# A change to a kernel

A Trainium2 kernel in raw Bass. Each change is traced through the code before it is run; then its result is given, and at the end why.

## The inputs

From the reference program:

~~~python
kernel_name = 'mk_seq_preln_d2_jaxref_r4_d2b7ec'
~~~

The reference program's inputs, by name, type and shape:

~~~text
L0_attn_x: float32 [4, 1024, 256]
L0_attn_wq_c: float32 [256]
L0_attn_wq_b: float32 [256]
L0_attn_wk_c: float32 [256]
L0_attn_wk_b: float32 [256]
L0_attn_wv_c: float32 [256]
L0_attn_wv_b: float32 [256]
L0_attn_wo_c: float32 [256]
L0_attn_wo_b: float32 [256]
L0_ffn_gate_W: float32 [8, 256]
L0_ffn_W_gate: float32 [8, 1024, 256]
L0_ffn_W_up: float32 [8, 1024, 256]
L0_ffn_W_down: float32 [8, 256, 1024]
L1_attn_w_in: float32 [256, 768]
L1_attn_w_gate: float32 [256, 512]
L1_attn_b_gate: float32 [512]
L1_attn_amplitudes: float32 [16, 21]
L1_attn_sharpness: float32 [16, 21]
L1_attn_offsets: float32 [16, 21]
L1_ffn_weight_fp8: float32 [256, 256]
L1_ffn_bias: float32 [256]
L1_ffn_input_scale: float32 [1]
L1_ffn_weight_scale: float32 [1]
~~~

## The kernel

This version passes the check below. Parts that the changes do not touch are left out, as marked.

~~~python
import numpy as np
from contextlib import ExitStack
from itertools import chain
import concourse.bass as bass
from concourse import mybir
FP32 = mybir.dt.float32
BF16 = mybir.dt.bfloat16
FP32R = mybir.dt.float32r
I32 = mybir.dt.int32
ALU = mybir.AluOpType
ACT = mybir.ActivationFunctionType
AX = mybir.AxisListType
P = 128
B, S, D = 4, 1024, 256
N = B * S
NT = N // P
BT = S // P
DC = D // P
H, HD = 16, 16
GH = 4
NG = H // GH
VW = HD + 1
EXPERTS, F = 8, 1024
# ... lines 24 to 26 left out
MOE_TILES = 2 * NT + EXPERTS - 1
SCORE_SCALE = HD ** -0.5
HALF = 512
PARTS = 2
Q_SLOTS = (0, 0, 1)
K_SLOTS = (0, 1, 0)
PAIR = 2
HEAD_ROWS = P // PAIR
SLOT_AT = 2
# ... lines 36 to 40 left out
DMA = 16
class Steps:
    def __init__(self, sem):
        self.sem, self.n = sem, 0
    def of(self, instruction):
        instruction.then_inc(self.sem, 1)
        self.n += 1
        return self.n
class Slots:
    def __init__(self, n, order, emptied, base=None):
        self.n, self.order, self.emptied = n, list(order), emptied
        self.at, self.value, count = {}, {}, dict(base or {})
        for i, job in enumerate(self.order):
            count[job[0]] = count.get(job[0], 0) + 1
            self.at[job], self.value[job] = i, count[job[0]]
    def slot(self, job):
        return self.at[job] % self.n
    def wait_empty(self, e, job):
        if self.at[job] >= self.n:
            before = self.order[self.at[job] - self.n]
            e.wait_ge(self.emptied[before[0]], self.value[before])
# ... lines 62 to 68 left out
class Machine:
    ENGINES = 5
    def __init__(self, nc, ctx):
        self.nc, self.ctx = nc, ctx
        self.keep = Arena(nc)
        self.psum = ctx.enter_context(nc.psum_tensor("psum", [P, 8 * HALF], FP32))[:, :]
        self.met = self.sem("met")
        self.dve = Steps(self.sem("dve_steps"))
# ... lines 77 to 83 stand in the diff
        return self.psum[:, slot * S:(slot + 1) * S]
    def meet(self, e, name):
# ... lines 86 to 94 stand in the diff
    return bass.AP(tensor=ap.tensor, offset=ap.offset, ap=[*[list(a) for a in ap.ap], [0, n]])
def repeat(ap, n):
    a = [list(x) for x in ap.ap]
    return bass.AP(tensor=ap.tensor, offset=ap.offset, ap=[a[0], [0, n], *a[1:]])
def alternate(*programs):
    running = list(programs)
    while running:
        running = [p for p in running if next(p, running) is not running]
# ... lines 103 to 107 left out
        sb = m.keep
# ... lines 109 to 114 left out
        m.before, m.zeros = sb("before", [P, P]), sb("zeros", [P, P])
# ... lines 116 to 135 left out
        sem = m.sem
# ... lines 137 to 143 left out
        self.turned, self.x_high, self.x_low = sem("p_turned"), sem("p_x_high"), sem("p_x_low")
        self.qk_full, self.high, self.squared = sem("p_qk_full"), sem("p_high"), sem("p_squared")
        self.low = sem("p_low")
        self.norm_full = sem("p_norm_full")
        self.v_full, self.v_out = sem("p_v_full"), sem("p_v_out")
class Project:
    HALVES, T, W, X = 2 * B, BT // 2, S // 2, 4
    PRODUCTS = ((0, 0), (1, 0), (0, 1))
    def __init__(self, m, signals, layer, v):
        self.m, self.s, self.layer, self.v = m, signals, layer, v
        self.before = layer * self.HALVES
    def prepare(self, sb, raw, weights, biases, parts, x_dram, combine=None):
        layer, T, W = self.layer, self.T, self.W
        n = f"L{layer}_"
        self.weights, self.biases, self.raw = weights, biases, raw
        self.parts = parts.rearrange("o i b (c p) t -> o i b p c t", p=P)
# ... lines 160 to 162 left out
        self.xn = sb(n + "xn", [P, 2, T, D])
# ... lines 164 to 166 left out
        self.stats, self.mv = sb(n + "stats", [P, T, 6]), sb(n + "mv", [P, 2, T, 2])
# ... lines 168 to 175 left out
        order = [("turn", 0)]
# ... lines 177 to 181 left out
        self.ring = Slots(3, order, {"turn": self.s.x_low, "qk": self.s.low, "v": self.s.v_out},
                          {"turn": self.before, "qk": 2 * self.before, "v": self.before})
# ... lines 184 to 218 left out
    def fetch(self, e, n):
# ... lines 220 to 241 left out
    def wait_weights(self, e):
        e.wait_ge(self.s.w_in, (9 if self.layer else 6) * DMA)
    def pe(self, e):
        self.turn_pe(e, 0)
        for n in range(self.HALVES):
# ... lines 247 to 253 left out
            tiles = self.v_pe(e, n)
# ... lines 255 to 260 left out
    def turn_pe(self, e, n):
        ps = self.m.wide(self.ring.slot(("turn", n)))
# ... lines 263 to 269 left out
    def qk_pe(self, e, n, op):
        job = ("qk", n, op)
        ps = self.m.wide(self.ring.slot(job))
# ... lines 273 to 275 left out
        last = (DC - 1, self.PRODUCTS[-1])
        for c in range(DC):
            for k in range(DC):
                for i, j in self.PRODUCTS:
                    mm = e.matmul(ps[:, c * self.W:(c + 1) * self.W],
# ... lines 281 to 285 left out
        ps = self.m.wide(self.ring.slot(("v", n)))
        self.ring.wait_empty(e, ("v", n))
        e.wait_ge(self.s.w_low, 3 * self.layer + 3)
        last = (DC - 1, self.PRODUCTS[-1])
# ... lines 290 to 341 left out
        ps = self.m.wide(self.ring.slot(("turn", n)))
# ... lines 343 to 349 left out
        ps, high = self.chunks(self.m.wide(self.ring.slot(("qk", n, op)))), self.split[0][:, op, :, :]
# ... lines 351 to 367 left out
    def v_act(self, e, n):
        ps = self.m.wide(self.ring.slot(("v", n)))
# ... lines 370 to 372 left out
    def dve(self, e):
        pieces = chain(*(self.normalise(e, n) for n in range(self.HALVES)))
# ... lines 375 to 398 left out
        steps, x = self.m.dve, self.x[:, n % self.X, :, :]
# ... lines 400 to 430 left out
    def turn_dve(self, e, n):
        ps = self.chunks(self.m.wide(self.ring.slot(("turn", n))))
# ... lines 433 to 435 left out
    def low_dve(self, e, n, op):
        ps = self.chunks(self.m.wide(self.ring.slot(("qk", n, op))))
        high, low = (self.split[i][:, op, :, :] for i in range(2))
        e.wait_ge(self.s.high, self.unit(n, op) + 1)
        if self.biases is None:
            split = e.tensor_tensor(low.bitcast(FP32R), ps, high, ALU.subtract)
        else:
            for c in range(DC):
                split = e.scalar_tensor_tensor(out=low[:, c, :].bitcast(FP32R), in0=ps[:, c, :],
# ... lines 445 to 447 left out
    def v_dve(self, e, n):
        ps = self.m.wide(self.ring.slot(("v", n)))
# ... lines 450 to 454 left out
    def norm_max(self, e, j):
        tiles = slice(j * NT // 2, (j + 1) * NT // 2)
# ... lines 457 to 462 left out
        steps = self.m.pool
# ... lines 464 to 469 left out
        steps, s = self.m.pool, n % 2
# ... lines 471 to 480 left out
class Bound:
    BANK = 4
    def __init__(self, m):
        sem = m.sem
        self.m = m
        self.by_dve, self.by_pe, self.root = (sem(f"b_{x}") for x in ("by_dve", "by_pe", "root"))
        at = self.BANK * HALF
        self.turned, self.row = m.psum[0:H, at:at + 4 * P], m.psum[0:1, at + HALF:at + HALF + H]
        self.shift = m.psum[:, at + HALF + 4 * H:at + HALF + 4 * H + 1]
    def dve(self, e, project, tables, table_range):
        m, s, steps, layer = self.m, self.m.bound, self.m.dve, project.layer
# ... lines 492 to 520 left out
    def pe(self, e, project, tables, beside):
        m, s, layer = self.m, self.m.bound, project.layer
        e.wait_ge(project.s.low, project.unit(project.HALVES - 1, 1) + 1)
# ... lines 524 to 538 left out
        s, steps = self.m.bound, self.m.act
# ... lines 540 to 542 left out
        e.activation(s[0:1, 10:11], s[0:1, 9:10], ACT.Exp, scale=0.5).then_inc(self.root, 1)
# ... lines 544 to 549 stand in the diff
        self.x_src = t["x"].rearrange("(u t p) d -> u p t d", p=P, t=self.T)
        self.x1_dst = x1_dram.rearrange("(p u t) d -> u p t d", p=P, t=self.T)
        self.rows_dst = rows_dram.rearrange("(p u t) d -> u p t d", p=P, t=self.T)
# ... lines 553 to 558 stand in the diff
        self.x1_out, self.rows_out = sem("c_x1_out"), sem("c_rows_out")
        self.emptied = {"wo": self.wo_out, "xn": self.xn_out, "logit": self.logit_out}
    def allocate(self, sb):
# ... lines 562 to 567 stand in the diff
        self.root, self.power = sb("c_root", [P, 2, T]), sb("c_power", [P, T])
# ... lines 569 to 580 stand in the diff
            yield [("rows", u, t)] + ([("store_rows", u)] if t == self.T - 1 else [])
    def logits(self, u):
        if u >= self.BY_PE:
            for t in range(self.T):
                yield [("xn", u, t)]
            for j in range(self.T // 2):
                yield [("logit", u, j)]
        else:
            for t in range(self.T):
# ... lines 590 to 597 stand in the diff
                         (self.gate[:, :, :], self.t["gate"].rearrange("(c p) n -> p c n", p=P)),
                         (self.gate_rows[:, :, :], across(self.t["gate_rows"], P))):
            e.dma_start(dst, src).then_inc(self.w_in, DMA)
    def wait_weights(self, e):
        e.wait_ge(self.w_in, 4 * DMA)
    def wait_stored(self, e):
        e.wait_ge(self.x1_out, DMA * self.UNITS)
        e.wait_ge(self.rows_out, DMA * self.UNITS)
    def sync(self, e, job):
        kind, u = job[0], job[1]
# ... lines 608 to 617 stand in the diff
        elif kind == "store_rows":
# ... lines 619 to 622 left out
    def pool_begin(self, e):
# ... lines 624 to 632 stand in the diff
                            ALU.add).then_inc(self.x_biased, 1)
        elif kind == "root":
# ... lines 635 to 637 left out
                e.wait_ge(self.normed, self.T * (u - 1))
# ... lines 639 to 644 stand in the diff
            return
# ... lines 646 to 661 stand in the diff
            e.wait_ge(self.normed, self.T * u + t + 1)
            for c in range(DC):
                tr = e.transpose(ps[:, c * P:(c + 1) * P], self.xn1[:, u % 2, t, c * P:(c + 1) * P],
                                 self.m.ident[:, :])
            tr.then_inc(self.xn_full, 1)
        elif kind == "logit":
            j = job[2]
            e.wait_ge(self.xn_out, self.T * (u - self.BY_PE) + 2 * (j + 1))
            for i in range(2):
                at = (2 * j + i) * P
                for k in range(DC):
                    mm = e.matmul(ps[:, i * EXPERTS:(i + 1) * EXPERTS], self.xnT[:, u % 2, k, at:at + P],
                                  self.gate[:, k, :], start=(k == 0), stop=(k == DC - 1))
            mm.then_inc(self.logit_full, 1)
    def dve(self, e, job, slots):
# ... lines 677 to 693 stand in the diff
        elif kind == "rows":
# ... lines 695 to 699 left out
            e.tensor_scalar(self.xn1[:, s, t, :], self.x1[:, s, t, :], self.mv[:, s, t, 0:1], self.root[:, s, t:t + 1],
                            ALU.subtract, ALU.mult).then_inc(self.normed, 1)
# ... lines 702 to 717 left out
    def act(self, e, job, slots):
        kind, u = job[0], job[1]
        if kind == "xn":
            t = job[2]
            e.wait_ge(self.xn_full, self.T * (u - self.BY_PE) + t + 1)
# ... lines 723 to 733 left out
class QueriesKeys:
# ... lines 735 to 741 left out
    def fill(self, e):
        for side in range(PAIR):
            rows = slice(side * HEAD_ROWS, side * HEAD_ROWS + SLOT_AT)
            for dst, value in ((self.ka, self.m.ones), (self.qa, self.m.zeros)):
                e.dma_start(dst[rows, :, :, :].rearrange("r s i (n c) -> r (s i n) c", c=P),
                            repeat(value[rows, :], 2 * PAIR * BT)).then_inc(self.made, DMA)
# ... lines 748 to 750 left out
        for op, slots, dst in ((0, Q_SLOTS, self.qa), (1, K_SLOTS, self.ka)):
# ... lines 752 to 757 left out
    def rows(self, side):
        at = side * HEAD_ROWS
        return slice(at, at + SLOT_AT + len(Q_SLOTS) * HD)
class Attention:
# ... lines 762 to 770 left out
    def __init__(self, m, layer, v, qk, tables, omT, order, close=None):
        self.v, self.qk = v, qk
        sem, n = m.sem, f"a{layer}_"
        self.m, self.layer, self.tables, self.omT, self.order, self.close = m, layer, tables, omT, order, close
# ... lines 775 to 777 left out
        self.moved = [sem(f"{n}moved{i}") for i in range(2)]
        if tables is not None:
            self.turned = sem(n + "turned")
# ... lines 781 to 784 left out
        self.lag = 2 if tables is None else 3
        self.plan()
    def plan(self):
# ... lines 788 to 794 stand in the diff
                          for i, (kind, emptied) in enumerate((("score0", self.biased[0]), ("score1", self.exped[1])))]
    def buffer(self, w):
        if self.tables is None:
            return self.m.wide(self.ring.slot(w))
        i = int(w[0] == "score1")
        return self.m.wide(i + self.rings[i].slot(w))
    def wait_empty(self, e, w):
# ... lines 802 to 834 stand in the diff
                    if half == 0 and kt == 0 and at:
                        work.append(("load", at + 1))
                        if at <= 2:
# ... lines 838 to 847 stand in the diff
        for part in close.logits(u - 1):
            work += part
        for t, part in enumerate(rows):
            work += part + [("xn", u, t)]
            if t >= 2 and t % 2 == 0:
# ... lines 853 to 858 stand in the diff
               (1, 1): ("divide", 1, 1), (1, 5): ("back", 1, 0), (0, 1): ("back", 2, 1)}
        def products():
            work.append(("pv", *behind.pop(0)))
        for at in range(len(self.order)):
            for half in range(2):
                for kt in range(BT):
                    for pair in range(PAIR):
                        work.append((f"score{pair}", at, half, kt))
                    if len(behind) >= self.lag:
                        products()
                    if (half, kt) in out:
                        kind, groups, which = out[half, kt]
# ... lines 871 to 878 left out
        self.work = work + [("square", last, 1), ("own", last, 1), ("back", last, 1)]
# ... lines 880 to 902 left out
    def outputs(self, at, half):
        bank = 6 + (2 * at + half) % 2
        return self.m.psum[:, bank * HALF:(bank + 1) * HALF]
# ... lines 906 to 959 left out
        return (self.tables is not None and (half, kt) in self.BY_POOL and (at > 0 or half > 0)
                and (at, half, kt) != (len(self.order) - 1, 1, BT - 1))
# ... lines 962 to 968 left out
    def pe(self, e):
        for w in self.work:
            if w[0] in ("score0", "score1"):
# ... lines 972 to 977 stand in the diff
        n = len(self.order) * 2 * BT
        e.wait_ge(self.biased[0], n)
# ... lines 980 to 985 stand in the diff
        ps = self.buffer(w)
# ... lines 987 to 992 left out
        for side in range(PAIR):
            rows = self.qk.rows(side)
            mm = e.matmul(ps[:, side * HALF:(side + 1) * HALF],
# ... lines 996 to 998 left out
        mm.then_inc(self.scored, 1)
    def products_pe(self, e, at, half, kt):
        g, b = self.order[at]
        O = self.outputs(at, half)
        n = self.eighth(at, half, kt)
        e.wait_ge(self.exped[0], n + 1)
# ... lines 1005 to 1010 stand in the diff
                          self.probs_of(n, i // PAIR)[:, side * HALF:(side + 1) * HALF], start=(kt == 0),
                          stop=(kt == BT - 1))
# ... lines 1013 to 1043 left out
    def wait_products(self, e, at, half):
        e.wait_ge(self.pv_done, self.eighth(at, half, BT - 1) + 1)
    def skip_shift(self, e, which):
        e.drain().then_inc(self.m.shifted[which], self.SHIFTED[which])
# ... lines 1048 to 1052 left out
    def copy_rows(self, e):
        self.qk.wait_made(e)
        for which in range(PAIR):
            e.wait_ge(self.m.shifted[which], self.SHIFTED[which] * (self.layer + 1))
        for side in range(PAIR):
            rows = self.qk.qa[side * HEAD_ROWS:side * HEAD_ROWS + 1, :, :, :]
            e.dma_start(rows[:, 1, :, :], rows[:, 0, :, :]).then_inc(self.m.shifted[2], DMA)
    def dve(self, e):
        steps = self.m.dve
# ... lines 1062 to 1064 left out
        for w in self.work:
            if w[0] == "score0" and self.tables is not None:
# ... lines 1067 to 1073 left out
                e.scalar_tensor_tensor(
                    out=self.probs_of(n, 0).rearrange("p (h q) -> p h q", h=PAIR),
                    in0=self.buffer(w).rearrange("p (h q) -> p h q", h=PAIR), scalar=SCORE_SCALE,
                    in1=self.bias_of(*w[1:], slice(0, PAIR)), op0=ALU.mult, op1=ALU.add).then_inc(self.biased[0], 1)
            elif w[0] == "score1" and self.tables is not None and not self.by_pool(*w[1:]):
# ... lines 1079 to 1081 left out
                e.scalar_tensor_tensor(
                    out=third, in0=self.bias_of(*w[1:], slice(PAIR, PAIR + 1)).rearrange("p h q -> p (h q)"),
# ... lines 1084 to 1089 stand in the diff
                self.divide(e, *w[1:])
            elif w[0] == "back":
                self.turn_back(e, *w[1:])
            elif self.close is not None:
                self.close.dve(e, w, self.ring)
    def turn(self, e, at, half):
        steps = self.m.dve
# ... lines 1097 to 1100 left out
        e.transpose(self.squares[:, :], self.outputs(at, half)).then_inc(self.moved[half], 1)
        squares = self.squares[:, :].rearrange("p (n c) -> p n c", c=32)
        e.wait_ge(self.moved[half], at + 1)
        a = steps.of(e.reciprocal(self.rec[:, :], squares[:, :, HD]))
        e.wait_ge(steps.sem, a)
        if at >= 2 and g % 2 == 0:
            e.wait_ge(self.close.turned, at - 1 + half)
        a = steps.of(e.tensor_tensor(self.divided[:, half, :].rearrange("p (n i d) -> p n i d", i=2, d=HD)[:, :, g % 2, :],
                                     squares[:, :, 0:HD], widen(self.rec[:, :], HD), ALU.mult))
        if g % 2:
            e.wait_ge(steps.sem, a)
            e.transpose(self.close.omT[:, b, g // 2, half * HALF:(half + 1) * HALF],
                        self.divided[:, half, :]).then_inc(self.close.turned, 1)
    def square(self, e, at, half):
        steps, squares = self.m.dve, self.squares[:, half, :]
# ... lines 1116 to 1122 left out
        e.reciprocal(self.rec[:, half, :],
                     squares.rearrange("p (n c) -> p n c", c=32)[:, :, HD]).then_inc(self.moved[half], 1)
    def divide(self, e, at, half):
        g, b = self.order[at]
        c, k = g // 2, 2 * b + half
        e.wait_ge(self.moved[half], at + 1)
        if c and g % 2 == 0 and k + 1 < 2 * B:
            e.wait_ge(self.turned, k + 2)
# ... lines 1131 to 1184 left out
class SlowAttention:
    def __init__(self, m, layer, v, qk, tables, order, fast):
        self.v, self.qk, self.fast = v, qk, fast
        self.m, self.layer, self.tables, self.order = m, layer, tables, order
# ... lines 1189 to 1193 left out
        self.PE = GH * BT + 1 + GH * BT * 3
# ... lines 1195 to 1210 left out
        for at, (g, b) in enumerate(self.order):
# ... lines 1212 to 1228 left out
    def scores(self, e, i, kt, keys_first):
        left, right = (self.qk.ka, self.qk.qa) if keys_first else (self.qk.qa, self.qk.ka)
        rows = self.qk.rows(i % PAIR)
        for j in range(S // HALF):
            mm = e.matmul(self.m.wide(0)[:, j * HALF:(j + 1) * HALF],
# ... lines 1234 to 1238 left out
        for at, (g, b) in enumerate(self.order):
# ... lines 1240 to 1263 left out
    def dve(self, e):
        ps = self.m.wide(0)
        self.qk.wait_made(e)
        for at, (g, b) in enumerate(self.order):
# ... lines 1268 to 1292 left out
            turned = self.m.psum[0:GH * BT, 0:P]
# ... lines 1294 to 1310 left out
    def turn(self, e, at, n):
        g, b = self.order[at]
        e.transpose(self.probs[:, :], self.m.wide(3)).then_inc(self.by_dve, 1)
# ... lines 1314 to 1317 left out
        if self.tables is None:
            e.tensor_tensor(self.divided[:, :].rearrange("p (n i d) -> p n i d", i=2, d=HD)[:, :, g % 2, :],
                            squares[:, :, 0:HD], widen(self.rec[:, :], HD), ALU.mult).then_inc(self.by_dve, 1)
            if g % 2:
                e.wait_ge(self.by_dve, n + 3)
                e.transpose(self.fast.close.omT[:, b, g // 2, :], self.divided[:, :]).then_inc(self.fast.close.turned, 2)
            return
        if self.fast.turns_before(at, 0):
            e.wait_ge(self.fast.turned, self.fast.turns_before(at, 0))
        q = HALF // 32
        for half in range(2):
# ... lines 1329 to 1331 left out
            if g % 2:
                e.wait_ge(self.by_dve, n + 3 + half)
                e.transpose(self.fast.half_of(g // 2, 2 * b + half),
                            self.fast.both_kept(g // 2, 2 * b + half, self.spare)).then_inc(self.fast.turned, 1)
    def act(self, e):
        e.preload_act_table_set(LN_EXP)
        for at in range(len(self.order)):
            pe = self.PE * at + GH * BT + 1
            dve = self.maxima_ready(at)
            for k in range(GH * BT):
# ... lines 1342 to 1344 left out
                else:
                    e.wait_ge(self.by_pe, pe + 3 * k + 1)
                    e.activation(self.probs[:, :], self.m.wide(0), ACT.Exp,
                                 scale=SCORE_SCALE).then_inc(self.by_act, 1)
# ... lines 1349 to 1356 stand in the diff
        for j in self.jobs:
            self.close.sync(e, j)
    def pe(self, e):
        for j in self.jobs:
            self.close.pe(e, j, self.ring)
# ... lines 1362 to 1371 left out
class BiasTables:
    TERMS, GROUPS, W = 21, 3, 2 * S
    R = H * TERMS // GROUPS
    PIECE = S
    PIECES = W // PIECE
    def __init__(self, m, t, tables):
        sem = m.sem
        self.m, self.t, self.tables = m, t, tables
# ... lines 1380 to 1384 left out
    def allocate(self, sb):
        R, W, G = self.R, self.W, self.GROUPS
# ... lines 1387 to 1405 left out
        steps, G, R = self.m.pool, self.GROUPS, self.R
# ... lines 1407 to 1449 left out
    def end_act(self, e):
        L = self.W - 1
# ... lines 1452 to 1456 left out
    def pe(self, e):
        e.wait_ge(self.signed, 2 * self.GROUPS + 1)
        for i in range(self.PIECES):
# ... lines 1460 to 1462 left out
            last = (self.PIECE // HALF - 1, self.GROUPS - 1)
            for j in range(self.PIECE // HALF):
                at = i * self.PIECE + j * HALF
                for g in range(self.GROUPS):
                    mm = e.matmul(self.m.psum[0:H, self.W + at:self.W + at + HALF], self.mask[:, g, :],
# ... lines 1468 to 1471 left out
    def ends_dve(self, e):
        steps, L, ends = self.m.dve, self.W - 1, self.ends
        n = 4
        for i in range(n):
# ... lines 1476 to 1478 left out
            last = steps.of(e.tensor_reduce(out=ends[:, 1, i:i + 1], in_=self.table[:, a:z], axis=AX.X, op=ALU.min,
# ... lines 1480 to 1489 left out
        steps = self.m.dve
# ... lines 1491 to 1494 left out
        self.ends, self.ends_of = sb("b_ends", [H, 2, 4]), sb("b_ends_of", [H, 2])
class Sinkhorn:
    ANEW = 3
    def __init__(self, m, la, pi):
        sem = m.sem
# ... lines 1500 to 1514 left out
        return sum(self.anew(k) for k in range(1, n))
    def allocate(self, sb):
        E = EXPERTS
# ... lines 1518 to 1521 left out
    def dve(self, e):
        steps, la, E = self.m.dve, self.la[:, :, :], EXPERTS
# ... lines 1524 to 1545 left out
        for n in range(1, SINKHORN_ITERS):
# ... lines 1547 to 1556 left out
            row = steps.of(e.tensor_tensor(la, la, widen(ls, E), ALU.subtract))
# ... lines 1558 to 1614 left out
DOWN_AT = 2 * DC * F
# ... lines 1616 to 1623 left out
        self.raw, self.low, self.high = (sb(f"e_w_{name}", [P, W_BUFS, WIDE]) for name in ("raw", "low", "high"))
# ... lines 1625 to 1636 left out
class Route:
    QUAD, ROUND, ROUNDS = 4, 8, 3
    TILES = MOE_TILES + MOE_TILES % 2
# ... lines 1640 to 1642 left out
        sem = m.sem
# ... lines 1644 to 1646 left out
        self.listed, self.turned = sem("r_listed"), sem("r_turned")
        self.hot, self.hot_done, self.ready = sem("r_hot"), sem("r_hot_done"), sem("r_ready")
        self.counts = m.psum[:, 0:2 * EXPERTS]
        self.rows = m.psum[0:1, HALF:HALF + self.PLAN * MOE_TILES]
        self.T = m.psum[:, 2 * HALF:2 * HALF + 2 * self.TILES]
    def allocate_constants(self, sb):
        E, J = EXPERTS, MOE_TILES
# ... lines 1654 to 1658 left out
    def allocate(self, sb):
        E, J, Q = EXPERTS, MOE_TILES, 2 * NT
# ... lines 1661 to 1664 left out
        self.tiles_i, self.tiles, self.upto = sb("r_tiles_i", [P, E], I32), sb("r_tiles", [P, E]), sb("r_upto", [P, E])
# ... lines 1666 to 1668 left out
        self.is_next, self.run_i, self.list = sb("r_is_next", [J, 4, E]), sb("r_run_i", [J, 1], I32), sb(
            "r_list", [J, self.PLAN])
# ... lines 1671 to 1679 left out
        steps = self.m.pool
# ... lines 1681 to 1711 left out
        steps, E, J, Q = self.m.dve, EXPERTS, MOE_TILES, 2 * NT
# ... lines 1713 to 1733 left out
        ones, tiles, tiles_i = self.m.ones[:, 0:E], self.tiles[:, :], self.tiles_i[:, :]
# ... lines 1735 to 1788 left out
        steps, J = self.m.dve, MOE_TILES
# ... lines 1790 to 1815 left out
        sem = m.sem
# ... lines 1817 to 2045 left out
class SecondClose:
    TILES = 4
    UNITS = NT // TILES
# ... lines 2049 to 2055 left out
        sem = m.sem
        self.m, self.t = m, t
        self.omT = omT.rearrange("p n d -> p (n d)").rearrange("p (c n) -> p c n", c=DC)
# ... lines 2059 to 2067 left out
        self.ring = Slots(4, self.pe_order(), {"gate": self.gated, "xq": self.xq_moved, "out": self.added})
    def pe_order(self):
        n = self.UNITS
        order = []
# ... lines 2072 to 2085 left out
    def allocate(self, sb, space):
        T, W = self.TILES, self.W
        self.sg, self.gv = sb("f_sg", [P, 2, 2, D]), sb("f_gv", [P, 2, D])
        self.stats, self.mv = sb("f_stats", [P, T, 6]), sb("f_mv", [P, 2, T, 2])
        self.rs, self.nb = sb("f_rs", [P, 2, T]), sb("f_nb", [P, 2, T])
        self.xn, self.step = sb("f_xn", [P, self.BEHIND, T, D]), sb("f_step", [P, 2, T, D])
# ... lines 2092 to 2103 left out
    def wait_weights(self, e):
        e.wait_ge(self.w_in, 7 * DMA)
# ... lines 2106 to 2108 left out
        steps = Steps(self.split)
        steps.n = 1
# ... lines 2111 to 2124 left out
        low = slice(self.LOW_ROW, self.LOW_ROW + 1)
# ... lines 2126 to 2141 left out
        for job in self.pe_order():
# ... lines 2143 to 2152 left out
        ps = self.m.wide(self.ring.slot(job))
# ... lines 2154 to 2161 left out
        ps = self.m.wide(self.ring.slot(job))
# ... lines 2163 to 2174 left out
        ps = self.m.wide(self.ring.slot(job))
# ... lines 2176 to 2245 left out
        steps, x = self.m.dve, self.x[:, u, 2 * i:2 * i + 2, :]
# ... lines 2247 to 2257 left out
        steps, s, T = self.m.dve, u % 2, self.TILES
# ... lines 2259 to 2270 left out
        steps, y = self.m.dve, self.xn[:, u % self.BEHIND, :, :]
# ... lines 2272 to 2277 left out
        steps = self.m.dve
# ... lines 2279 to 2294 left out
        steps, s = self.m.pool, u % 2
# ... lines 2296 to 2308 left out
class Program:
    def __init__(self, nc, ctx, t, out_dram):
# ... lines 2311 to 2313 left out
        parts = scratch("qk_parts", [2, PARTS, B, D, S])
        x1_dram, x2_dram = scratch("x1", [N, D]), scratch("x2", [N, D])
        rows, y_dram = scratch("token_rows", [N, D]), scratch("results", [1 + 2 * N + MOE_TILES * P, D])
        tables = scratch("tables", [3, H, 2 * S])
# ... lines 2318 to 2333 left out
        sb = Arena(nc)
# ... lines 2335 to 2338 left out
        self.close = FirstClose(m, t, x1_dram, rows, la)
        self.close.allocate(first)
        order = [(g, b) for b in range(B) for g in range(NG)]
# ... lines 2342 to 2344 left out
        sb, stored = Arena(nc), Arena(nc)
# ... lines 2346 to 2382 left out
        om = second("om1", [P, NT, D])
# ... lines 2384 to 2417 left out
    def tensor(self, e):
        m = self.m
        self.constants.wait(e)
        for layer in range(2):
            last_tiles = self.project[layer].pe(e)
            self.bound.pe(e, self.project[layer], self.tables if layer else None, last_tiles)
            m.meet(e, "pe")
            flag = self.flag(e)
            with e.If(flag > 0):
                self.fast[layer].pe(e)
# ... lines 2428 to 2439 stand in the diff
                self.sinkhorn.pe(e, self.tables.pe(e))
                self.route.pe(e)
                self.experts.pe(e)
                m.meet(e, "pe")
        m.meet(e, "pe")
    def vector(self, e):
# ... lines 2446 to 2448 left out
        for layer in range(2):
# ... lines 2450 to 2453 left out
            m.meet(e, "dve")
            flag = self.flag(e)
            with e.If(flag > 0):
                m.dve = Steps(self.branch_dve[layer])
                self.fast[layer].dve(e)
                m.dve = steps
# ... lines 2460 to 2465 stand in the diff
                if layer == 0:
                    self.fast[0].skip_shift(e, 0)
# ... lines 2468 to 2474 stand in the diff
                m.meet(e, "dve")
# ... lines 2476 to 2479 left out
                m.meet(e, "dve")
        m.meet(e, "dve")
    def scalar(self, e):
        m = self.m
        e.preload_act_table_set(LN_EXP)
        for layer in range(2):
# ... lines 2486 to 2489 left out
            m.meet(e, "act")
            flag = self.flag(e)
            with e.If(flag > 0):
                if layer == 0:
                    self.close.load_weights(e)
                self.fast[layer].act(e)
# ... lines 2496 to 2501 stand in the diff
                self.slow[layer].act(e)
                if layer == 0:
# ... lines 2504 to 2510 stand in the diff
                m.meet(e, "act")
# ... lines 2512 to 2520 left out
    def gpsimd(self, e):
# ... lines 2522 to 2525 left out
        for layer in range(2):
            self.project[layer].pool(e)
            m.meet(e, "pool")
            flag = self.flag(e)
            with e.If(flag > 0):
# ... lines 2531 to 2533 left out
                m.pool = steps
# ... lines 2535 to 2540 stand in the diff
                    self.fast[0].skip_shift(e, 2)
                    self.slow_close.pool(e)
                else:
                    self.fast[1].wait_first(e, 0)
# ... lines 2545 to 2551 stand in the diff
                    self.second_close.pool(e)
            if layer == 0:
                m.meet(e, "pool")
# ... lines 2555 to 2557 left out
                m.meet(e, "pool")
        m.meet(e, "pool")
    def sync(self, e):
        m = self.m
        self.constants.wait(e)
        for layer in range(2):
# ... lines 2564 to 2576 left out
            with e.If(flag < 1):
# ... lines 2578 to 2581 left out
                else:
# ... lines 2583 to 2589 stand in the diff
                project.wait_stored(e)
                self.fast[layer].sync(e)
# ... lines 2592 to 2597 stand in the diff
                self.tables.store(e)
                self.weights.sync(e)
                self.experts.sync(e, self.tables.wait_stored, self.project[1].fetch_ahead)
                m.meet(e, "sync")
        m.meet(e, "sync")
# ... lines 2603 to 2610 left out
def kernel(**inputs):
# ... lines 2612 to 2650 left out
    for name, value in laid.items():
        value = np.ascontiguousarray(value)
        arrays[f"in_{name}"] = value
        tensors[name] = nc.dram_tensor(f"in_{name}", value.shape, mybir.dt.from_np(value.dtype),
                                       kind="ExternalInput").ap()
# ... lines 2656 to 2660 left out
~~~

## The check

Each version is built for the chip and then run in the instruction-level simulator with its race detector on. The run must end, and the outputs must be finite and agree with the reference within bounds. A version can fail by a data race, a semaphore race, a deadlock, NaN or inf, wrong values, a read of memory that it has not written, or a refusal by the build. The simulator fills memory that was never written with NaN and refuses most reads of bytes that still belong to an earlier tile.

## Change 1, to the kernel above

~~~diff
--- before.py
+++ after.py
@@ -77,7 +77,6 @@
         self.act = Steps(self.sem("act_steps"))
         self.pool = Steps(self.sem("pool_steps"))
         self.meetings = {}
-        self.met_apart = self.sem("met_apart")
     def sem(self, name):
         return self.ctx.enter_context(self.nc.semaphore(name))
     def wide(self, slot):
@@ -86,9 +85,8 @@
         n = self.meetings[name] = self.meetings.get(name, 0) + 1
         e.drain().then_inc(self.met, 1)
         e.wait_ge(self.met, self.ENGINES * n)
-    def meet_apart(self, e):
-        e.drain().then_inc(self.met_apart, 1)
-        e.wait_ge(self.met_apart, self.ENGINES)
+    def pass_by(self, e):
+        e.drain().then_inc(self.met, 1)
 def across(row, parts):
     return bass.AP(tensor=row.tensor, offset=row.offset, ap=[[0, parts], *[list(x) for x in row.ap]])
 def widen(ap, n):
@@ -544,6 +542,7 @@
 class FirstClose:
     T, UNITS, LAST = BT // 2, 2 * B, 2 * B - 1
     BY_PE = LAST - 1
+    SINGLES = 3 * DC
     def __init__(self, m, t, x1_dram, rows_dram, la):
         sem = m.sem
         self.m, self.la = m, la
@@ -553,6 +552,7 @@
         self.t = t
         self.w_in, self.x_in, self.x_biased = sem("c_w_in"), [sem(f"c_x_in{i}") for i in range(2)], sem("c_x_biased")
         self.turned, self.wo_full, self.wo_out = sem("c_turned"), sem("c_wo_full"), sem("c_wo_out")
+        self.parted = sem("c_parted")
         self.measured, self.rooted, self.normed = sem("c_measured"), sem("c_rooted"), sem("c_normed")
         self.xn_full, self.xn_out = sem("c_xn_full"), sem("c_xn_out")
         self.logit_full, self.logit_out = sem("c_logit_full"), sem("c_logit_out")
@@ -562,6 +562,7 @@
         T = self.T
         self.omT = sb("c_omT", [P, B, DC, S])
         self.wo, self.bo = sb("wo", [P, DC, D]), sb("bo", [P, D])
+        self.wo_high, self.wo_low = sb("wo_high", [P, DC, D]), sb("wo_low", [P, DC, D])
         self.gate, self.gate_rows = sb("gate", [P, DC, EXPERTS]), sb("gate_rows", [P, EXPERTS, D])
         self.x, self.xnT = sb("c_x", [P, 2, T, D]), sb("c_xnT", [P, 2, DC, T * P])
         self.stats, self.mv = sb("c_stats", [P, T, 6]), sb("c_mv", [P, 2, T, 2])
@@ -569,12 +570,12 @@
         self.product = sb("c_product", [P, 2, D])
     def allocate_rows(self, sb):
         self.x1, self.xn1 = (sb(f"c_{name}", [P, 2, self.T, D]) for name in ("x1", "xn1"))
-    def pieces(self, u):
-        return ((0, D),) if u == self.LAST else ((0, D // 2), (D // 2, D))
+        self.om_high, self.om_low = (sb(f"c_om_{name}", [P, 2, DC, HALF]) for name in ("high", "low"))
+    def parts(self, b):
+        return [("part", 2 * b + half, c) for c in range(DC) for half in range(2)]
     def heavy(self, u):
         for t in range(self.T):
-            for a, z in self.pieces(u):
-                yield [("wo", u, t, a, z)] + ([("stats", u, t)] if z == D else [])
+            yield [("wo", u, t), ("stats", u, t)]
     def behind(self, u):
         yield [("store_x1", u), ("root", u), *([("fetch", u + 2)] if u + 2 < self.UNITS else [])]
         for t in range(self.T):
@@ -590,8 +591,8 @@
                 for i in range(0, EXPERTS, 2):
                     yield [("gate", u, t, i)]
             yield [("scale", u)]
-    def wo_count(self, u, t, z):
-        return 2 * self.T * u + (t + 1 if u == self.LAST else 2 * t + (2 if z == D else 1))
+    def wo_count(self, u, t):
+        return self.T * u + t + 1
     def load_weights(self, e):
         for dst, src in ((self.wo[:, :, :], self.t["wo"].rearrange("(c p) n -> p c n", p=P)),
                          (self.bo[:, :], across(self.t["bo"], P)),
@@ -608,10 +609,10 @@
         s = u % 2
         if kind == "fetch":
             if u >= 2:
-                e.wait_ge(self.wo_out, self.wo_count(u - 2, self.T - 1, D))
+                e.wait_ge(self.wo_out, self.wo_count(u - 2, self.T - 1))
             e.dma_start(self.x[:, s, :, :], self.x_src[u, :, :, :]).then_inc(self.x_in[s], DMA)
         elif kind == "store_x1":
-            e.wait_ge(self.wo_out, self.wo_count(u, self.T - 1, D))
+            e.wait_ge(self.wo_out, self.wo_count(u, self.T - 1))
             if u:
                 e.wait_ge(self.x1_out, DMA * u)
             e.dma_start(self.x1_dst[u, :, :, :], self.x1[:, s, :, :]).then_inc(self.x1_out, DMA)
@@ -624,9 +625,22 @@
         a = self.m.pool.of(e.memset(self.power[:, :], -0.5))
         e.wait_ge(self.m.pool.sem, a)
         self.wait_weights(e)
+        self.part(e, self.wo_high[:, :, :], self.wo_low[:, :, :], self.wo[:, :, :])
+    def part(self, e, high, low, whole):
+        steps = self.m.pool
+        a = steps.of(e.tensor_copy(high.bitcast(FP32R), whole))
+        e.wait_ge(steps.sem, a)
+        e.tensor_tensor(low.bitcast(FP32R), whole, high, ALU.subtract).then_inc(self.parted, 1)
     def pool(self, e, job):
         kind, u = job[0], job[1]
         s, steps = u % 2, self.m.pool
+        if kind == "part":
+            c, b, half = job[2], u // 2, u % 2
+            e.wait_ge(self.turned, 4 * b + half + 2 * c + 1)
+            if u >= 2:
+                e.wait_ge(self.wo_full, self.wo_count(u - 2, self.T - 1))
+            self.part(e, self.om_high[:, s, c, :], self.om_low[:, s, c, :],
+                      self.omT[:, b, c, half * HALF:(half + 1) * HALF])
         if kind == "fetch":
             e.wait_ge(self.x_in[s], DMA * (u // 2 + 1))
             e.tensor_tensor(self.x[:, s, :, :], self.x[:, s, :, :], repeat(self.bo[:, :], self.T),
@@ -639,6 +653,21 @@
             a = steps.of(e.tensor_scalar(root, self.mv[:, s, :, 1], LN_EPS, None, ALU.add))
             e.wait_ge(steps.sem, a)
             e.tensor_tensor(root, root, self.power[:, :], ALU.pow).then_inc(self.rooted, 1)
+    def wait_parts(self, e, u):
+        e.wait_ge(self.parted, 1 + 4 * (u // 2) + u % 2 + 3)
+    def single(self, e, out, u, t, i):
+        om, w = ((self.om_high, self.wo_high), (self.om_high, self.wo_low), (self.om_low, self.wo_high))[i % 3]
+        return e.matmul(out, om[:, u % 2, i // 3, t * P:(t + 1) * P].bitcast(FP32R), w[:, i // 3, :].bitcast(FP32R),
+                        start=(i == 0), stop=(i == self.SINGLES - 1))
+    def add(self, e, u, t, z, ps):
+        s = u % 2
+        if t == 0:
+            e.wait_ge(self.x_biased, u + 1)
+            if u >= 2:
+                e.wait_ge(self.x1_out, DMA * (u - 1))
+        e.wait_ge(self.wo_full, self.wo_count(u, z - 1))
+        e.tensor_tensor(self.x1[:, s, t:z, :], ps.rearrange("p (t d) -> p t d", d=D), self.x[:, s, t:z, :],
+                        ALU.add).then_inc(self.wo_out, z - t)
     def pe(self, e, job, slots):
         kind, u = job[0], job[1]
         if kind not in self.emptied:
@@ -646,16 +675,11 @@
         ps = self.m.wide(slots.slot(job))
         slots.wait_empty(e, job)
         if kind == "wo":
-            t, a, z = job[2:]
-            b, half = u // 2, u % 2
-            if t == 0 and a == 0:
-                if u == 0:
-                    self.wait_weights(e)
-                e.wait_ge(self.turned, 4 * b + half + 3)
-            at = (half * self.T + t) * P
-            for k in range(DC):
-                mm = e.matmul(ps[:, 0:z - a], self.omT[:, b, k, at:at + P], self.wo[:, k, a:z], start=(k == 0),
-                              stop=(k == DC - 1))
+            t = job[2]
+            if t == 0:
+                self.wait_parts(e, u)
+            for i in range(self.SINGLES):
+                mm = self.single(e, ps[:, 0:D], u, t, i)
             mm.then_inc(self.wo_full, 1)
         elif kind == "xn":
             t = job[2]
@@ -677,17 +701,11 @@
         kind, u = job[0], job[1]
         s, steps = u % 2, self.m.dve
         if kind == "wo":
-            t, a, z = job[2:]
-            if t == 0 and a == 0:
-                e.wait_ge(self.x_biased, u + 1)
-                if u >= 2:
-                    e.wait_ge(self.x1_out, DMA * (u - 1))
-            e.wait_ge(self.wo_full, self.wo_count(u, t, z))
-            e.tensor_tensor(self.x1[:, s, t, a:z], self.m.wide(slots.slot(job))[:, 0:z - a], self.x[:, s, t, a:z],
-                            ALU.add).then_inc(self.wo_out, 1)
+            t = job[2]
+            self.add(e, u, t, t + 1, self.m.wide(slots.slot(job))[:, 0:D])
         elif kind == "stats":
             t = job[2]
-            e.wait_ge(self.wo_out, self.wo_count(u, t, D))
+            e.wait_ge(self.wo_out, self.wo_count(u, t))
             n = steps.of(e.bn_stats(self.stats[:, t, :], self.x1[:, s, t, :]))
             e.wait_ge(steps.sem, n)
             e.bn_aggr(self.mv[:, s, t, :], self.stats[:, t, :]).then_inc(self.measured, 1)
@@ -788,7 +806,8 @@
         if self.tables is None:
             self.plan_first()
             emptied = {"score0": self.exped[0], "score1": self.exped[1], **self.close.emptied}
-            self.ring = Slots(3, [w for w in self.work if w[0] in emptied], emptied)
+            self.ring = Slots(3, [w for w in self.work if w[0] in emptied], emptied,
+                              {"wo": self.close.T * self.close.BY_PE})
         else:
             self.plan_second()
             self.rings = [Slots(i + 1, [w for w in self.work if w[0] == kind], {kind: emptied})
@@ -802,33 +821,37 @@
         (self.ring if self.tables is None else self.rings[int(w[0] == "score1")]).wait_empty(e, w)
     def plan_first(self):
         work, behind, close, last = [], [], self.close, len(self.order) - 1
-        heavy, light, waiting = [], [], []
+        heavy, light = [], []
         def products():
             at, half, kt = behind.pop(0)
             work.append(("pv", at, half, kt))
             if kt == BT - 1:
+                g, b = self.order[at]
+                u = 2 * b + half
                 work.append(("turn", at, half))
-                if self.order[at][0] == NG - 1:
-                    u = 2 * self.order[at][1] + half
+                if g % 2:
+                    work.append(("part", u, g // 2))
+                if g == NG - 1 and b == B - 1:
                     heavy.extend(close.heavy(u))
-                    waiting.append(u)
-        def begin():
-            work.extend(heavy.pop(0))
-            if waiting and len(heavy) % len(list(close.heavy(0))) == 0:
-                u = waiting.pop(0)
-                light.extend(chain(close.behind(u), close.logits(u)))
         for at in range(len(self.order)):
             for half in range(2):
+                tiles = self.projected(at, half)
+                singles = [("single", *tile, i) for tile in tiles for i in range(close.SINGLES)]
                 for kt in range(BT):
                     for pair in range(PAIR):
                         work.append((f"score{pair}", at, half, kt))
                     if len(behind) >= self.lag:
                         products()
-                    ends = at == last and half == 1
-                    if heavy and (kt in (3, 5, 7) or ends):
-                        begin()
-                        if ends and heavy and kt >= BT - 2:
-                            begin()
+                    if kt > self.lag:
+                        n = -(-len(singles) // (BT - kt))
+                        work.extend(singles[:n])
+                        singles = singles[n:]
+                    if tiles and kt == BT - 1:
+                        work.append(("sum", *tiles[0]))
+                        work.extend(("stats", *tile) for tile in tiles)
+                        if half == 1:
+                            u = tiles[0][0]
+                            light.extend(chain(close.behind(u), close.logits(u)))
                     if light:
                         work.extend(light.pop(0))
                     behind.append((at, half, kt))
@@ -838,10 +861,12 @@
                             work.append(("fetch", at - 1))
         u = close.LAST
         while behind:
+            work += heavy.pop(0)
             products()
-        rows = [x for part in light for x in part if x[0] != "xn" and x[0] != "logit"]
-        work += rows
-        for part in heavy:
+        while len(heavy) > close.T:
+            work += heavy.pop(0)
+        ends, *rows = close.behind(u - 1)
+        for part in (*light, ends, *rows, *heavy):
             work += part
         ends, *rows = close.behind(u)
         work += ends
@@ -853,6 +878,9 @@
                 work.append(("logit", u, t // 2 - 1))
         work.append(("logit", u, self.close.T // 2 - 1))
         self.work = work
+    def projected(self, at, half):
+        g, b = self.order[at]
+        return [(2 * (b - 1) + g, 2 * half + i) for i in range(2)] if b and g < 2 else []
     def plan_second(self):
         work, behind, last = [], [], len(self.order) - 1
         out = {(1, BT - 1): ("square", 0, 0), (0, 3): ("square", 1, 1), (0, 6): ("divide", 1, 0),
@@ -972,6 +1000,9 @@
                 self.score_pe(e, w)
             elif w[0] == "pv":
                 self.products_pe(e, *w[1:])
+                last = w[1:]
+            elif w[0] == "single":
+                self.single_pe(e, *last, *w[1:])
             elif self.close is not None:
                 self.close.pe(e, w, self.ring)
     def wait_scores_read(self, e):
@@ -980,6 +1011,15 @@
         e.wait_ge(self.exped[1], n)
     def wait_scored(self, e):
         e.wait_ge(self.scored, len(self.order) * 2 * BT * PAIR)
+    def single_pe(self, e, at, half, kt, u, t, i):
+        if t % 2 == 0 and i == 0:
+            e.wait_ge(self.moved[1 - half], at + half)
+            self.close.wait_parts(e, u)
+        mm = self.close.single(e, self.beside(half, t), u, t, i)
+        if i == self.close.SINGLES - 1:
+            mm.then_inc(self.close.wo_full, 1)
+    def beside(self, half, t):
+        return self.outputs(0, 1 - half)[:, t % 2 * D:(t % 2 + 1) * D]
     def score_pe(self, e, w):
         _, at, half, kt = w
         s, pair = at % 2, int(w[0] == "score1")
@@ -1005,6 +1045,9 @@
         e.wait_ge(self.exped[1] if self.tables is None else self.multiplied, n + 1)
         if kt == 0 and at:
             e.wait_ge(self.moved[half], at)
+            if self.tables is None:
+                for u, t in self.projected(*divmod(2 * at + half - 1, 2))[1:]:
+                    e.wait_ge(self.close.wo_out, self.close.wo_count(u, t))
         for i in range(GH):
             h, side = g * GH + i, i % PAIR
             pv = e.matmul(O[32 * i:32 * (i + 1), :], self.v[:, b * BT + kt, h * VW:h * VW + 32],
@@ -1084,6 +1127,9 @@
                     scalar=1.0 / SCORE_SCALE, in1=third, op0=ALU.mult, op1=ALU.add).then_inc(self.biased[1], 1)
             elif w[0] == "turn":
                 self.turn(e, *w[1:])
+            elif w[0] == "sum":
+                u, t = w[1:]
+                self.close.add(e, u, t, t + 2, self.outputs(0, 1 - t // 2))
             elif w[0] == "square":
                 self.square(e, *w[1:])
             elif w[0] == "own":
@@ -1349,8 +1395,9 @@
 class SlowClose:
     def __init__(self, close):
         self.close = close
-        parts = chain([[("fetch", 0), ("fetch", 1)]], *(chain(close.heavy(u), close.behind(u), close.logits(u))
-                                                        for u in range(close.UNITS)))
+        parts = chain([[("fetch", 0), ("fetch", 1)]],
+                      *(chain([close.parts(u // 2)] if u % 2 == 0 else [], close.heavy(u), close.behind(u),
+                              close.logits(u)) for u in range(close.UNITS)))
         self.jobs = [j for part in parts for j in part]
         self.ring = Slots(3, [j for j in self.jobs if j[0] in close.emptied], close.emptied)
     def sync(self, e):
@@ -2428,12 +2475,13 @@
                 if layer:
                     self.fast[1].wait_scores_read(e)
                     self.second_close.pe(e)
+                    m.pass_by(e)
             with e.If(flag < 1):
                 self.slow[layer].pe(e)
                 if layer == 0:
                     self.slow_close.pe(e)
                 else:
-                    m.meet_apart(e)
+                    m.meet(e, "pe")
                     self.second_close.pe(e)
             if layer == 0:
                 m.meet(e, "pe")
@@ -2460,6 +2508,7 @@
                 begin = steps.n
                 if layer:
                     self.second_close.dve(e)
+                    m.pass_by(e)
             with e.If(flag < 1):
                 m.dve = Steps(self.branch_dve[layer])
                 self.slow[layer].dve(e)
@@ -2468,7 +2517,7 @@
                     self.slow_close.dve(e)
                 m.dve = steps
                 if layer:
-                    m.meet_apart(e)
+                    m.meet(e, "dve")
                     steps.n = begin
                     self.second_close.dve(e)
             if layer == 0:
@@ -2496,6 +2545,7 @@
                 if layer:
                     e.preload_act_table_set(SIGMOID)
                     self.second_close.act(e)
+                    m.pass_by(e)
             with e.If(flag < 1):
                 if layer == 0:
                     self.close.load_weights(e)
@@ -2504,7 +2554,7 @@
                     self.fast[0].skip_shift(e, 1)
                     self.slow_close.act(e)
                 else:
-                    m.meet_apart(e)
+                    m.meet(e, "act")
                     e.preload_act_table_set(SIGMOID)
                     self.second_close.act(e)
             if layer == 0:
@@ -2535,6 +2585,7 @@
                 begin = steps.n
                 if layer:
                     self.second_close.pool(e)
+                    m.pass_by(e)
             with e.If(flag < 1):
                 if layer == 0:
                     m.pool = Steps(self.branch_pool)
@@ -2545,7 +2596,7 @@
                     self.fast[1].wait_others(e, 0)
                     self.second_close.clear_bias(e)
                     run(self.second_close.split_weights(e))
-                    m.meet_apart(e)
+                    m.meet(e, "pool")
                 m.pool = steps
                 if layer:
                     steps.n = begin
@@ -2583,7 +2634,7 @@
                     self.fast[1].wait_first(e, 0)
                     self.fast[1].wait_others(e, 0)
                     self.second_close.load_weights(e)
-                    m.meet_apart(e)
+                    m.meet(e, "sync")
                     self.second_close.sync(e)
             with e.If(flag > 0):
                 self.fast[layer].load(e, 1)
@@ -2592,6 +2643,7 @@
                 if layer:
                     self.fast[1].wait_scored(e)
                     self.second_close.sync(e)
+                    m.pass_by(e)
             if layer == 0:
                 m.meet(e, "sync")
                 self.tables.load(e)
~~~

### Trace

1. Hunks in order.
 - `met_apart` and `meet_apart` go; `pass_by` increments `met` with no wait.
 - FirstClose gains `SINGLES = 6`, semaphore `parted`, and tiles `wo_high/low` and `om_high/low` ([P,2,DC,512]). `pieces` goes, and `heavy` yields one ("wo",u,t) and one ("stats",u,t) per tile.
 - `wo_count` becomes 4u+t+1.
 - Pool gets `part`; PE gets `single`; DVE gets `add`.
 - `Slots` gets base {"wo": T*BY_PE}.
 - `plan_first` places singles, sum, stats and part.
 - `single_pe` and `beside` use banks 6/7; `products_pe` waits on `wo_out`.
 - SlowClose adds parts.
 - Program swaps `meet_apart` for `meet` or `pass_by`.

2. `met` counts. Each engine calls `meet` at trace time, and `self.meetings[name]` rises per call. Layer 1's fast branch does `pass_by` (+1), and its slow branch does `meet` (+1, wait 5n). Only one branch runs, so each engine adds one to `met` either way, and the final `meet` waits for 5(n+1). Does the fast path's missing wait create a wait that different increments can meet? The tail waits for 5(n+1), which is every engine's total of n+1. An engine that passes by can reach the tail meeting early and add twice, but the total 5(n+1) needs every engine to have added all its increments. Nobody waits at 5n in the fast branch. On sync the order of the Ifs is `flag < 1` before `flag > 0`; only one executes. Closed.

3. Shapes. With BT=8, T=4, UNITS=8, LAST=7, BY_PE=6. S=1024, HALF=512. order = [(g,b) for b for g], 16 entries, NG=4. `projected(at,half)`: for b≥1 and g<2 it gives u=2(b-1)+g and tiles t=2*half, 2*half+1. For b=1..3 this covers u=0..5, four tiles each. The remaining u=6,7 go through `heavy` (b==B-1, g==3). The base {"wo": 4*6=24} matches: `wo_count(6,0)=25`, and 24 tiles come from sums with `then_inc(wo_out, z-t=2)`. Slots value for the first wo is 25. Closed.

4. `parted` counts. `part` issues one increment for wo (1), then one per ("part",u,c). In the fast plan, parts follow turns for odd g: b, g=1 half 0 (u=2b,c=0), half 1 (2b+1,c=0), g=3 half 0 (2b,c=1), half 1. After u=2b's c=1 the count is 1+4b+3, and after u=2b+1 it is 1+4b+4. `wait_parts`: 1+4(u//2)+u%2+3 gives 4+4b for even and 5+4b for odd. Matches. The slow order is `parts(b)`: c outer, half inner, the same. `turned` waits 4b+half+2c+1: DVE's `turn` increments once per odd-g half, so g=1 half0 gives 4b+1, half1 4b+2, g=3 half0 4b+3. Matches. The slow path increments by 2 per odd g: after c=0 it is 4b+2, after c=1 4b+4. Fine.

5. Pool `part` waits for buffer reuse: `om_high[:, s]` for u≥2 waits `wo_full ≥ wo_count(u-2,3)=4(u-1)`. When is part(2,c=0) issued? After turn of (g=1,b=1) half 0. Singles of u=0 run at g=0,b=1 (at=4) and u=1 at g=1,b=1 (at=5). Part(2,0) needs wo_full≥4, all u=0 tiles, done at at=4. Part(3,0), after turn (5, half 1), needs wo_full≥8; u=1's tiles 2,3 are singles in (5, half 1), whose `wo_full` comes at kt 3..7. The PE does not wait on Pool there except through `wait_parts(1)`, already satisfied. Closed for deadlock. Does the slow order hold? `parts(b)` precedes heavy(2b) and all of heavy(2b-1) is earlier. Fine.

6. Singles. lag=2, so n appears at kt 3..7: ceil(12/5)=3, then 9/4→3, 6/3→2, 4/2→2, 2/1→2; sum 12. At kt=7 the "sum" follows the singles. `single_pe` first waits `moved[1-half] ≥ at+half`. For half=0, bank = outputs(0,1), i.e. bank 7, last holding (at-1, half 1), whose turn makes moved[1]=at. Its last pv is issued at kt=1 (lag 2: behind holds two entries; at kt=0 the pv kt=6, at kt=1 the pv kt=7), so turn precedes kt=3. For half=1, bank 6 held (at, half 0), moved[0]=at+1. Matches. `outputs` uses bank 6+(2at+half)%2 = 6+half, agreeing.

7. Two column groups share bank 7: t%2 picks columns 0:256 or 256:512. The Trainium skill's PSUM page says a `first_mm` clears the written bits of the whole bank on the quadrants it writes, and two groups open at once in the same bank and quadrant that both use `first_mm` lose partial sums. Here tile t's six singles all finish before tile t+1's first, as `singles` is ordered by tile. The second group's `start` clears bits only after the first group stopped, leaving its data. Between them, pv goes into the other bank: at half=0, kt≥3, behind.pop gives (at,0,kt-2), bank 6. Not bank 7. Good.

8. Release. `products_pe` at kt==0 and at: waits moved[half]≥at, then for `projected(*divmod(2at+half-1,2))[1:]` waits `wo_out ≥ wo_count(u,t)`. Writing bank 6+half was the singles' bank in phase index 2at+half-1, whose singles use bank 6+(1-(1-half)) = 6+half. Correct. t is the odd tile, count 4u+t+1, and sum adds 2. Does the DVE sum come before this PE wait matters in the plan? Sum at kt=7; pv kt=0 of the next half comes at its kt=2. Fine. At the last tiles, at=13 half 1 is followed by at=14; 12,13 are b=3 and covered. After at=13, no more.

9. DVE `add` for t=0 waits `x_biased ≥ u+1` and `x1_out ≥ 16(u-1)`. Only t==0 waits, the second sum follows in order. wo_full wait = 4u+z. Sum reads [128,512] of the bank. u=0's fetch: the retained plan lines emit ("load",at+1) and ("fetch",at-1) if at≤2, so fetch 0 and 1 come early. Behind(u) fetches u+2, `light` extended when half==1. Behind(0) at at=4: store, root, fetch 2; then u=1 at at=5 needs x fetched at at=2. u=2 at at=8. The light list: behind is 1+4 parts; logits gives t parts 4*4+1=17 (E/2 per tile) → 22 parts, 16 slots per at. From at=4's kt=7: one popped each kt. at=5: 16 more; at=5's end adds 22 with 5 left. at=6,7: 32 slots, clearing 27. Behind(1)'s fetch 3 pops about at=6. Closed. Stats of u=1 (4 tiles) are issued before all of u=0's light finishes: `mv` by s, `xn1` by s. u=2's sum at at=8 waits the x1 store; x1 row reads by u=0 are on DVE, "rows" finishing at at=5. The `stats` tile [P,T,6] is overwritten per u behind DVE's `bn_aggr`: the retained waits on `measured` appear in root before the rows. u=1's stats(1,0) at at=5 kt=7 (half 0) comes after u=0's behind "root"/rows, which waited on rooted. Closed.

10. Last stretch. At loop end, `behind` holds two and light includes u=5's leftovers: u=4 at at=12 and u=5 at at=13 add 44 parts at (12,15),(13,15); slots from (12,kt=7 half 1) are 1+16+32=49. All 44 pop before the end: light is empty. heavy: turn of (15,0) extends heavy(6) at kt=1 of half 1, four items. Then `while behind: work += heavy.pop(0); products()`: two heavy(6) items, then the second products adds turn(15,1), part(7,1) and heavy(7): heavy = 2+4 =6. `while len(heavy) > 4` pops two. Now `behind(6)` ends and rows, then heavy(7). Logits(6) and (7) are by the PE path (u≥6): the retained lines emit xn and logit for u-1 and u. ("logit") waits `xn_out`≥..., with ring order by work. Fetch 7: behind(5) held fetch 7, popped near at=14. Good. rows for u=6 emit here; `normed` waits follow.

11. Ring deadlock: "wo" heads in three slots emptied by `wo_out` with value 25..32; DVE jobs are in the same work order, and heavy yields its stats right after. Heavy(6) wo placed before the final pv: PE waits parts(6)=1+12+3=16, needing part(6,1), placed after turn(15,0). Pool's part(6,1) waits turned≥15 and wo_full≥wo_count(4,3)=20. Fine. PE's single use of `last` needs pv before; at=4, ok.

12. Operand legality. `single` bitcasts om/w to FP32R; `part` writes high with FP32R output and low via FP32R output, on Pool into SBUF, legal. Is the `high` read in the subtract of unbitcast fp32 written by FP32R? `wait_ge(steps.sem, a)` orders it. For "part" kind, `pool` has an `if kind == "part":` followed by `if kind == "fetch"` with elifs; "part" matches none. Does Pool's loop run "part"? It runs `pool(e, job)`; the loop over work is not printed. PE: "part" not in emptied → return. sync `kind` falls through. "sum" and "single" jobs on Pool and sync fall through by kind, and act acts on neither. On SlowClose, dve and pe handle wo.

13. omT overwrite: is omT's `[P,B,DC,S]` indexed by b? Yes, so there is no reuse. wo reads on Pool wait `wait_weights` in `pool_begin`. `wo_high` is read by PE only after `parted`≥4. Does PE still need `wait_weights` for `self.gate`? The removed `if u == 0: self.wait_weights(e)` was PE's own wait; now `gate` matmul follows `xn_out`, downstream of Pool's `parted` increment, which follows Pool's wait on `w_in`. So it is ordered transitively.

14. Space. `om_high`/`om_low`: 2·2·512·4 = 8 KiB each, 16 KiB; `wo_high/low` 2 KiB each, 4 KiB. Growth is 20 KiB per partition; the arena totals lie in left-out lines and cannot be formed. `allocate_rows` places om in an arena that may overlay project buffers; Pool writes om after the meet, as x1 was written, and part runs inside the branch.

15. `pool_begin` moves wo split; in the slow branch `m.pool = Steps(self.branch_pool)`, and `steps = self.m.pool` follows it. Branch-private semaphores agree. `parted` is incremented in only one branch. PSUM collision between the DVE sum on bank 6+(1-half) and PE in bank 6+half: different banks. Score buffers use banks 0..5. Closed.

16. Weighing. Counts, banks and release waits all agree in both branches. The riskiest new access is the singles' write to the idle output bank while its neighbour accumulates, closed by `e.wait_ge(self.moved[1 - half], at + half)` before and the `wo_out` wait in `products_pe` after. The remaining doubt is the unprinted arena total and numerical use of FP32R. The forecast is a pass.

Verdict before the run: it passes the check (chance of passing: 75 in 100).

### Result

The version passed the check. It also gave the right result on a Trainium2 chip.

## Why change 1 passed

A near version failed with a data race:

~~~text
RaceCondition: Single-core race (core 0)
READ(A0f_probs) without proper synchronization with prior op WRITE(A0f_probs) which is Activation instruction #141, but this READ is only synchronized with Activation instructions through #140.
Prior Instruction I-44501 : ACT Activation wait:S[a0_pv_done]>=14 out=[dt.float32@A0f_probs_set+3072:[[8192, 128], [1, 1024]]] in=[dt.float32@psum_set+2048:[[4096, 128], [1, 1024]], 0, 0.25, 0] func=ActivationFunctionType.Exp  update:S[a0_exped1]++1
[cut]
~~~

From that version to this one:

~~~diff
--- before.py
+++ after.py
@@ -1047,6 +1047,5 @@
             e.wait_ge(self.moved[half], at)
             if self.tables is None:
-                n = 2 * at + half - 1
-                for u, t in self.projected(n // 2, n % 2)[1:]:
+                for u, t in self.projected(*divmod(2 * at + half - 1, 2))[1:]:
                     e.wait_ge(self.close.wo_out, self.close.wo_count(u, t))
         for i in range(GH):
~~~

The new wait on `wo_out` stands inside `products_pe`, between `n = self.eighth(at, half, kt)` and the matmul that reads `self.probs_of(n, i // PAIR)`. That `n` must survive. The passing code computes the phase inline, `self.projected(*divmod(2 * at + half - 1, 2))[1:]`, so `n` stays the eighth that the two `exped` waits covered.

The near version wrote `n = 2 * at + half - 1` there. The waits had already used the right `n`; only the read address changed. Where `self.tables is None`, the rebinding runs whenever `kt == 0 and at`, even if `projected` returns nothing. At at=1, half=0 the eighth is 16, but `n` becomes 1.

The message fits. The exponential waits for `a0_pv_done` 14 and writes 1024 values at +3072 of a row of 8192, updating `a0_exped1`. With four slots of two 1024-wide halves (an inference; the layout is not printed), that is eighth 17, slot 1, pair 1. Eighth 1 also maps to slot 1. The PE's `exped` waits here reached only eighth 16. The ring of three had already made it wait for eighth 17's first exponential, before the second scores of eighth 18. Eighth 17's second exponential is then one Activation instruction beyond, as #140 against #141 says. The part of the message shown does not name the reading instruction, but the two versions differ only in this rebinding, and `probs_of(n, i // PAIR)` is the printed read of the probabilities that follows it.

The deciding rule comes from the code and the message: a read must use the index its wait covered.

The bank reuse is also held: `moved[1 - half]` precedes the singles, and `wo_out` precedes the next products.

The trace in hindsight. The forecast was right. Steps 6 to 8 decided it: the singles enter bank 6+(1-half) after `moved`, tile groups follow one another, and the next products wait for `wo_out`. Recounted, one clause is false: step 10 begins by saying that `light` holds u=5's leftovers at the loop end, and its own count of 44 parts against 49 slots then shows that `light` is empty. Nothing rested on that clause.

Step 8 quoted the new `projected` wait without asking whether it disturbs `n`, which `probs_of(n, i // PAIR)` uses afterwards; that is the near version's fault, and this version does not have it. Step 9's `measured` waits, step 12's Pool loop and step 14's arena rested on left-out lines; the pass settles that the build fits and the FP32R sums meet the bounds.

To carry over. When a wait is inserted between the computation of an index and its last use, check that the inserted lines do not rebind that name: the earlier waits then cover one buffer while the instruction reads another.
